# A change to a kernel

A Trainium2 kernel in raw Bass. Each change is traced through the code before it is run; then its result is given, and at the end why.

## The inputs

From the reference program:

~~~python
kernel_name = 'mk_adj_ffn_d1_adj_r2_c386f8'
~~~

The reference program's inputs, by name, type and shape:

~~~text
x: float32 [64, 128, 128]
adj: int32 [64, 128, 128]
L0_gnn_weight: float32 [3, 128, 128]
L0_gnn_w_ih: float32 [384, 128]
L0_gnn_w_hh: float32 [384, 128]
L0_gnn_b_ih: float32 [384]
L0_gnn_b_hh: float32 [384]
L0_ffn_W1: float32 [128, 512]
L0_ffn_b1: float32 [512]
L0_ffn_Wg: float32 [512, 8]
L0_ffn_bg: float32 [8]
L0_ffn_Wd: float32 [8, 512, 128]
L0_ffn_bd: float32 [8, 128]
~~~

## The kernel

This version passes the check below. Parts that the changes do not touch are left out, as marked.

~~~python
import concourse.bass as bass
from concourse import mybir
from contextlib import ExitStack
fp32 = mybir.dt.float32
f32r = mybir.dt.float32r
bf16 = mybir.dt.bfloat16
i32 = mybir.dt.int32
u32 = mybir.dt.uint32
ALU = mybir.AluOpType
ACT = mybir.ActivationFunctionType
AX = mybir.AxisListType
P = 128
GR = 4
NT = GR * P
LAYERS = 3
QUAD = 4
UNITS = QUAD * LAYERS
def build(nc, x, adj, W, w_ih, w_hh, b_ih, b_hh, W1, b1, Wg, bg, Wd, bd, out):
    GRAPHS = x.shape[0]
    GROUPS = GRAPHS // GR
    QUADS = GROUPS // QUAD
# ... lines 22 to 24 left out
    CT = P // KC
    E = Wd.shape[0]
    EPS = 1e-5
    REGION = TOK + P
    ROW = P + 16
    MEAN, RSTD, PROB, TOKEN = P, P + 1, P + 2, P + 3
# ... lines 31 to 46 left out
    with ctx:
        def sb(name, shape, dt=fp32):
            return ctx.enter_context(nc.sbuf_tensor(name, shape, dt))
        def sem(name):
            return ctx.enter_context(nc.semaphore(name))
        ident = sb("ident", [P, P])
        half = sb("half", [P, QUAD * GR])
        before = sb("before", [P, P], bf16)
# ... lines 55 to 69 left out
        xrow = sb("xrow", [P, GRAPHS, ROW])
        xres = xrow[:, :, 0:P]
        adj_i = sb("adj_i", [P, GRAPHS, P], i32)
        A = sb("A", [P, QUAD, NT])
        hT = sb("hT", [P, QUAD, NT])
        hT_hi, hT_lo = sb("hT_hi", [P, QUAD, NT], f32r), sb("hT_lo", [P, QUAD, NT], f32r)
        bands, hn = sb("bands", [P, 2, NT]), sb("hn", [P, 2, NT])
        ag_hi, ag_lo = sb("ag_hi", [P, 2, NT], f32r), sb("ag_lo", [P, 2, NT], f32r)
        r_sb, cand = sb("r_sb", [P, 2, NT]), sb("cand", [P, 2, NT])
        n_sb, diff = sb("n_sb", [P, 2, NT]), sb("diff", [P, 2, NT])
# ... lines 80 to 87 stand in the diff
        sh, mt = (sb(n, [P, 2, GR, E]) for n in ("sh", "mt"))
# ... lines 89 to 95 stand in the diff
        ecap = sb("ecap", [P, E])
        base = sb("base", [P, E])
        iot = sb("iot", [P, GR * E], i32)
        ecap_i = sb("ecap_i", [P, E], i32)
        tri_i = sb("tri_i", [P, E, E], i32)
        tri = sb("tri", [P, E, E])
# ... lines 102 to 115 left out
        HT = adj_f[:, 0:2 * KC * NT].rearrange("p (b k n) -> p b k n", b=2, k=KC)
# ... lines 117 to 124 left out
        LG = (pX, pAG)
        TAB = pF[0:1, P:4 * P]
        hh_in, ih_in, wl_in = sem("hh_in"), sem("ih_in"), sem("wl_in")
        ffn_in = sem("ffn_in")
        padded = sem("padded")
        b_in = sem("b_in")
        x_in, adj_in = [sem("x_in"), sem("x_in_odd")], [sem("adj_in"), sem("adj_in_odd")]
        passed = sem("passed")
        blank_ok = sem("blank_ok")
        c_id, c_msk, c_gp, c_dv = sem("c_id"), sem("c_msk"), sem("c_gp"), sem("c_dv")
        hh_tr, ih_tr, wl_tr, wt_sb, wf_ps = (sem(n) for n in ("hh_tr", "ih_tr", "wl_tr", "wt_sb", "wf_ps"))
        whi_done, wlo_done = sem("whi_done"), sem("wlo_done")
        w1_hi_done, w1_lo_done = sem("w1_hi_done"), sem("w1_lo_done")
        hh_ps, r_ps, z_ps, in_ps, ag_ps, t_ps = (
            sem(n) for n in ("hh_ps", "r_ps", "z_ps", "in_ps", "ag_ps", "t_ps"))
        aghi_ok, r_ok, z_ok, n_ok, hthi_ok, h0_ok, h0hi_ok = (
            sem(n) for n in ("aghi_ok", "r_ok", "z_ok", "n_ok", "hthi_ok", "h0_ok", "h0hi_ok"))
# ... lines 142 to 156 stand in the diff
        e_in, e_xn, e_t, e_xhi, e_xlo, e_w1, e_h, e_y, e_yb, e_yo, e_out = (
            sem("e_" + n) for n in ("in", "xn", "t", "xhi", "xlo", "w1", "h", "y", "yb", "yo", "out"))
        e_home = sem("e_home")
        e_out = [e_out] + [sem(f"e_out{n}") for n in range(1, SETS)]
        e_in = [e_in] + [sem(f"e_in{n}") for n in range(1, RING)]
        def hold(eng, s, value):
            if not isinstance(value, int) or value > 0:
                eng.wait_ge(s, value)
# ... lines 165 to 170 left out
        UN = UNITS * QUADS
        KINDS = {"all": (0, 1, 2), "first": (0,), "later": (1, 2), "inner": (0, 1), "last": (2,)}
        def layer(u):
            return (u % UNITS) // QUAD
        def exists(u):
            return 0 <= u < UN
        def first(u):
            return exists(u) and layer(u) == 0
        def made(kind, u):
            return sum(1 for v in range(u + 1) if layer(v) in KINDS[kind])
        def by_graph(o):
            return o.rearrange("p (s g e) -> p g s e", s=QP, g=GR)
        def banded(u):
            return (u // 2 + 1) * QP * 16
        def group(u):
            return (u // UNITS) * QUAD + u % QUAD
# ... lines 187 to 194 stand in the diff
            return GATE_STATS + (g // QUAD) * UNITS + (g % QUAD) * 2
        FIRST_STEPS = 3
        RETIRE = (6, 12)
        ACT_UNITS = 2
# ... lines 199 to 204 stand in the diff
            return 0 <= s < n
        FFN_LOADS = 16 * (5 + KC)
        def slots(sg):
            return min(GR, SLOTS - sg * GR)
        def cols(sg):
            return slots(sg) * P
# ... lines 211 to 214 left out
        def _(sp):
            xv = x.rearrange("g n c -> n g c")
            av = adj.rearrange("g s t -> s g t")
            def load_x(g):
                sp.dma_start(xres[:, g * GR:(g + 1) * GR, :], xv[:, g * GR:(g + 1) * GR, :]).then_inc(x_in[g % 2], 16)
# ... lines 220 to 242 left out
            for u in range(UN):
# ... lines 244 to 246 left out
                k = u - (2 * UNITS - QUAD)
# ... lines 248 to 287 left out
        def _(pool):
# ... lines 289 to 298 left out
            nc.gpsimd.memset(half[:], -0.5).then_inc(c_gp, 1)
# ... lines 300 to 308 left out
            nc.gpsimd.memset(xrow[:, :, TOKEN + 1:ROW], 0.0).then_inc(g_tok, 1)
            def old_state(u):
                g, b = u % QUAD, u % 2
                hold(pool, n_ok, made("all", u))
                nc.gpsimd.tensor_tensor(diff[:, b, :], hT[:, g, :], n_sb[:, b, :], ALU.subtract).then_inc(diff_ok, 1)
                hold(pool, diff_ok, made("all", u))
                nc.gpsimd.tensor_tensor(diff[:, b, :], z_sb[:, g, :], diff[:, b, :], ALU.mult).then_inc(zd_ok, 1)
            def residual(u):
                hold(pool, hn_ok, u + 1)
# ... lines 318 to 328 stand in the diff
                    state_low(0)
            def state_low(u):
                hold(pool, hthi_ok, made("inner", u))
                nc.gpsimd.tensor_tensor(hT_lo[:, u % QUAD, :], hT[:, u % QUAD, :], hT_hi[:, u % QUAD, :].bitcast(fp32),
                                        ALU.subtract).then_inc(htlo_ok, 1)
# ... lines 334 to 379 stand in the diff
                    pool.wait_ge(g_prob, g + 1)
                    pool.wait_ge(g_pos, g + 1)
                    settle(pool)
                    for j in range(GR):
                        nc.gpsimd.indirect_dma_start(
                            out=sorted_rows, out_offset=bass.IndirectOffsetOnAxis(ap=pos[:, g, j:j + 1], axis=0),
                            in_=xrow[:, g * GR + j, :], in_offset=None).then_inc(g_early if g < EARLY else g_late, 16)
            def step(s):
                if inside(s - 1, SGROUPS):
                    b = (s - 1) % SETS
                    pool.wait_ge(e_home, s)
                    for j in range(slots(s - 1)):
                        pool.wait_ge(e_yo, (s - 1) * GR + j + 1)
                        settle(pool)
                        nc.gpsimd.indirect_dma_start(
# ... lines 395 to 402 stand in the diff
                step_gnn(s)
            for s in range(3, GROUPS + 3):
                gate_step(s)
            for s in range(1, SGROUPS + 1):
                step(s)
                if s in RETIRE:
                    nc.gpsimd.drain()
        @block.tensor
        def _(pe):
# ... lines 412 to 415 left out
            def weight_turned(k, o, done):
                for j in range(3):
                    last = nc.tensor.transpose(o[:, j * P:(j + 1) * P], wraw[:, 3 * k + j, :], ident[:])
                last.then_inc(done, 1)
# ... lines 420 to 422 left out
            def unit_turned(u):
                hold(pe, xn_ok, made("first", u))
                hold(pe, h0_ok, made("first", u - 1))
                for j in range(GR):
                    last = nc.tensor.transpose(by_graph(pT[:])[:, j], xn[:, u % QUAD, j * P:(j + 1) * P],
                                               ident[:].rearrange("p (s e) -> p s e", s=QP))
                last.then_inc(t_ps, 1)
            def neighbours(u):
                if layer(u) == 0:
                    hold(pe, adj_ok, made("first", u))
                    rows_of = xn[:, u % QUAD, :]
# ... lines 434 to 436 left out
                for j in range(GR):
                    c = slice(j * P, (j + 1) * P)
                    last = nc.tensor.matmul(by_graph(pAG[:])[:, j], rows_of[:, c],
                                            A[:, u % QUAD, c].rearrange("p (s e) -> p s e", s=QP), start=True, stop=True)
                last.then_inc(ag_ps, 1)
# ... lines 442 to 462 left out
            def first_sums(s):
                hold(pe, h0hi_ok, made("first", s))
# ... lines 465 to 469 left out
                hold(pe, h0lo_ok, made("first", s))
                for k, o in enumerate((pR, pZ, pGH)):
                    last = nc.tensor.matmul(o[:], whh_hi[:, k * P:(k + 1) * P], hT_lo[:, s, :], start=False, stop=(k == 2))
                last.then_inc(hh_ps, 1)
            def step_gnn(s):
# ... lines 475 to 477 left out
                elif exists(s):
                    if layer(s) == 0:
                        hold(pe, h0hi_ok, made("first", s))
                        hold(pe, h0lo_ok, made("first", s))
# ... lines 482 to 484 left out
                    for k, (o, freed) in enumerate(((pR, r_ok), (pZ, z_ok), (pGH, rhn_ok))):
                        hold(pe, freed, made("all", s - 1))
                        w = slice(k * P, (k + 1) * P)
                        last = three(o[:], whh_hi[:, w], whh_lo[:, w], hT_hi[:, g, :], hT_lo[:, g, :],
                                     start=True, stop=(k == 2))
                    last.then_inc(hh_ps, 1)
                u = s + 1
                if first(u):
# ... lines 493 to 495 left out
                if exists(s):
# ... lines 497 to 504 left out
                    for k, (o, done) in enumerate(((pR, r_ps), (pZ, z_ps), (pGI, in_ps))):
                        if k == 2:
                            hold(pe, cand_ok, made("all", s - 1))
                        w = slice(k * P, (k + 1) * P)
# ... lines 509 to 512 left out
            def turned(g):
                pe.wait_ge(g_xn_act, g + 1)
                if g >= ACT_ROWS:
                    pe.wait_ge(g_xn, g - ACT_ROWS + 1)
                hold(pe, g_xlo, g)
                for j in range(GR):
                    last = nc.tensor.transpose(pT[:, j * P:(j + 1) * P], xn[:, g % 4, j * P:(j + 1) * P], ident[:])
                last.then_inc(g_t, 1)
            HB = (pR, pZ, pGH, pGI)
            def hidden(xb, chunks, done, n=NT):
                for k in chunks:
                    w = slice(k * P, (k + 1) * P)
                    three(HB[k][:, 0:n], w1_hi[:, w], w1_lo[:, w], hT_hi[:, xb, 0:n], hT_lo[:, xb, 0:n],
                          start=True, stop=True).then_inc(done, 1)
            def gate_step(s):
                if inside(s + 1, GROUPS):
                    turned(s + 1)
                if s + 1 == GROUPS:
                    hold(pe, g_xlo, GROUPS)
                    turned_rows(0)
                if s == GROUPS:
                    rows_ready(0)
                    pe.wait_ge(g_h, GROUPS * KC - 2)
                    hidden(0, (0, 1), e_w1)
                    turned_rows(1)
                if inside(s, GROUPS):
# ... lines 539 to 543 left out
                    pe.wait_ge(g_xhi, s + 1)
                    pe.wait_ge(g_xlo, s + 1)
                    hold(pe, g_h, s * KC - 2)
                    hidden(s % 2, (0, 1), g_w1)
                if inside(s - 1, GROUPS):
                    if s == 1:
                        pe.wait_ge(ffn_in, FFN_LOADS)
                    pe.wait_ge(g_h, s * KC)
                    hold(pe, g_lgT, s - 2)
                    for k in range(KC):
                        quarter = HT[:, (s - 1) % 2, k, :].rearrange("p (g q t) -> p q g t", g=GR, q=P // CT)
                        for q in range(P // CT):
                            last = nc.tensor.matmul(LG[(s - 1) % 2][q * CT:(q + 1) * CT, 0:P], wg_sb[:, k, :], quarter[:, q, :, :],
                                                    start=(k == 0), stop=(k == KC - 1), tile_position=(0, q * CT))
                    last.then_inc(g_lg, 1)
                if inside(s, GROUPS):
# ... lines 560 to 562 left out
                    hold(pe, g_h, s * KC)
                    hidden(s % 2, (2, 3), g_w1)
                if s == GROUPS:
                    pe.wait_ge(g_h, GROUPS * KC)
                    hidden(0, (2, 3), e_w1)
                if inside(s - 2, GROUPS):
# ... lines 569 to 577 left out
                    for j in range(1, GR + 1):
                        last = nc.tensor.matmul(pF[:, j * E:(GR + 1) * E], ones[:],
                                                oh[:, b, 0:GR + 1 - j, :].rearrange("p g e -> p (g e)"),
                                                start=False, stop=(j == GR))
                    last.then_inc(g_rk, 1)
                    if s == EARLY + 4:
                        table(1)
            def table(n):
                pe.wait_ge(t_made, n * 3)
                hold(pe, tab_ok, n - 1)
                for k in range(3):
                    last = nc.tensor.matmul(TAB[:, k * P:(k + 1) * P], tab[:, k:k + 1], ident[:],
                                            start=True, stop=True)
                last.then_inc(tab_ps, 1)
# ... lines 592 to 595 left out
            def turned_rows(sg):
                pe.wait_ge(e_xn, sg * GR + slots(sg))
                for j in range(slots(sg)):
                    last = nc.tensor.transpose(pT[:, j * P:(j + 1) * P], xn[:, sg % 2, j * P:(j + 1) * P], ident[:])
                last.then_inc(e_t, 1)
# ... lines 601 to 607 left out
            def expert(sg, j, o, at):
                for k in range(KC):
                    last = nc.tensor.matmul(o, HT[:, sg % 2, k, j * P:(j + 1) * P], wd_sb[:, bass.ds(at + k * P, P)],
                                            start=(k == 0), stop=(k == KC - 1))
                return last
# ... lines 613 to 618 left out
            def step(s):
# ... lines 620 to 628 left out
                if inside(s - 1, SGROUPS):
                    o = (pX, pAG)[(s - 1) % 2]
                    if s - 1 < 2:
                        pe.wait_ge(g_lgT, GROUPS - 1 + (s - 1))
                    pe.wait_ge(e_h, s * KC)
                    if s - 1 < FINE:
                        hold(pe, e_yb, (s - 2) * GR)
                        for j in range(GR):
                            last = expert(s - 1, j, o[:, j * P:(j + 1) * P], at[j])
                        last.then_inc(e_y, GR)
# ... lines 639 to 672 left out
        def _(act):
# ... lines 674 to 688 left out
                                     pGH[:, P:3 * P].rearrange("p (l i j) -> p l j i", l=LAYERS - 1, j=QP),
                                     ACT.Copy).then_inc(wt_sb, 1)
                act.wait_ge(hh_tr, 1)
                nc.scalar.activation(whh_hi[:], pZ[:, 0:3 * P], ACT.Copy).then_inc(whi_done, 1)
                rows_turned_high(0)
            def new_state(u):
# ... lines 695 to 707 stand in the diff
                                                bias=gshift[:, at:at + 1], scale=xrow[:, at, RSTD:PROB])
                if part == 1 or g >= ACT_ROWS:
                    last.then_inc(g_xn_act, 1)
            def rows_turned_high(u):
                hold(act, t_ps, made("first", u))
                nc.scalar.activation(hT_hi[:, u % QUAD, :], pT[:], ACT.Copy).then_inc(h0hi_ok, 1)
            def reset(u):
                hold(act, r_ps, made("all", u))
                nc.scalar.activation(r_sb[:, u % 2, :], pR[:], ACT.Sigmoid, bias=bsum[:, 0:1]).then_inc(r_ok, 1)
            def update(u):
                hold(act, z_ps, made("all", u))
                nc.scalar.activation(z_sb[:, u % QUAD, :], pZ[:], ACT.Sigmoid, bias=bsum[:, 1:2]).then_inc(z_ok, 1)
            def rows_turned(u):
                act.wait_ge(h0lo_ok, made("first", u))
# ... lines 722 to 730 left out
            def first_step(s):
# ... lines 732 to 736 left out
                if u >= ACT_UNITS:
# ... lines 738 to 755 left out
            def step_gnn(s):
# ... lines 757 to 761 left out
                if s >= 3 and first(s + ahead(s)[NORMAL]):
                    normalise(s + ahead(s)[NORMAL])
                if inside(s - GATE_ROWS, 2 * ACT_ROWS):
                    gate_rows((s - GATE_ROWS) // 2, (s - GATE_ROWS) % 2)
                if first(u):
# ... lines 767 to 772 left out
                if first(u):
# ... lines 774 to 780 left out
            def turned_high(g):
                act.wait_ge(g_t, g + 1)
                nc.scalar.activation(hT_hi[:, g % 2, :], pT[:], ACT.Copy).then_inc(g_xhi, 1)
            def gelus(hb, s, chunks, ready, done, n=NT):
                for k in chunks:
                    hold(act, ready, s * KC + k + 1)
                    nc.scalar.activation(HT[:, hb, k, 0:n], HB[k][:, 0:n], ACT.Gelu, bias=b1c[:, k:k + 1]).then_inc(done, 1)
            HB = (pR, pZ, pGH, pGI)
            def gate_step(s):
# ... lines 790 to 796 left out
                if inside(s, GROUPS):
                    hold(act, g_lg, s - 1)
                    gelus(s % 2, s, (0, 1), g_w1, g_h)
# ... lines 800 to 804 left out
                if inside(s - 2, GROUPS):
# ... lines 806 to 808 left out
                    nc.scalar.activation(th[:, b, :, :], sh[:, b, :, :], ACT.Tanh, scale=0.5).then_inc(g_th, 1)
                if inside(s, GROUPS):
                    gelus(s % 2, s, (2, 3), g_w1, g_h)
# ... lines 812 to 832 left out
        def _(dve):
            tt, ts = nc.vector.tensor_tensor, nc.vector.tensor_scalar
            stt, red = nc.vector.scalar_tensor_tensor, nc.vector.tensor_reduce
            nc.vector.memset(blank[:], 0.0).then_inc(blank_ok, 1)
            dve.wait_ge(c_gp, 8)
            def row_stats(u, part):
                dve.wait_ge(x_in[group(u) % 2], (group(u) // 2 + 1) * 16)
                for j in part:
# ... lines 841 to 867 stand in the diff
                           xrow[:, at, RSTD:PROB].to_broadcast([P, P]), ALU.subtract, ALU.mult)
            def turned_low(g):
                dve.wait_ge(g_xhi, g + 1)
                tt(hT_lo[:, g % 2, :], pT[:], hT_hi[:, g % 2, :].bitcast(fp32), ALU.subtract).then_inc(g_xlo, 1)
            def adjacency(u):
                dve.wait_ge(adj_in[group(u) % 2], (group(u) // 2 + 1) * 16)
                ts(A[:, u % QUAD, :].rearrange("p (g n) -> p g n", g=GR),
                   adj_i[:, graph0(u):graph0(u) + GR, :], 0, None, ALU.not_equal).then_inc(adj_ok, 1)
            def first_rows_low(u):
                dve.wait_ge(h0hi_ok, made("first", u))
                tt(hT_lo[:, u % QUAD, :], pT[:], hT_hi[:, u % QUAD, :].bitcast(fp32), ALU.subtract).then_inc(h0lo_ok, 1)
            def fused_low(l):
                dve.wait_ge(whi_done, l + 2)
                tt(wf_lo[:, l, :], WF[l][:, 0:3 * P], wf_hi[:, l, :].bitcast(fp32), ALU.subtract).then_inc(wlo_done, 1)
            def opening():
                row_stats(0, range(GR))
                row_moments(0)
                row_stats(1, range(GR))
                dve.wait_ge(rstd_ok, 1)
                normalise(0, 0)
                normalise(0, 1)
                row_moments(1)
                normalise(0, 2)
                normalise(0, 3).then_inc(xn_ok, 1)
                adjacency(0)
                dve.wait_ge(whi_done, 1)
                tt(whh_lo[:], pZ[:, 0:3 * P], whh_hi[:].bitcast(fp32), ALU.subtract).then_inc(wlo_done, 1)
                normal_rows(1)
                first_rows_low(0)
            def first_step(s):
                neighbours_low(s)
                if s == 0:
                    dve.wait_ge(b_in, 32)
                    tt(bsum[:], bi[:], bh[:], ALU.add).then_inc(c_dv, 1)
                    fused_low(0)
                    row_stats(2, range(GR))
                    row_moments(2)
                    adjacency(1)
# ... lines 906 to 911 stand in the diff
                    row_moments(3)
# ... lines 913 to 918 stand in the diff
                    fused_low(2)
                    first_rows_low(3)
                    state(0)
                    reset(2)
                    candidate(2)
            def neighbours_low(u):
                hold(dve, aghi_ok, made("all", u))
                tt(ag_lo[:, u % 2, :], pAG[:], ag_hi[:, u % 2, :].bitcast(fp32), ALU.subtract).then_inc(aglo_ok, 1)
            def reset(u):
                hold(dve, r_ok, made("all", u))
                stt(cand[:, u % 2, :], pGH[:], bh[:, 2:3], r_sb[:, u % 2, :], ALU.add, ALU.mult).then_inc(rhn_ok, 1)
            def candidate(u):
                hold(dve, in_ps, made("all", u))
                hold(dve, rhn_ok, made("all", u))
                tt(cand[:, u % 2, :], pGI[:], cand[:, u % 2, :], ALU.add).then_inc(cand_ok, 1)
            def state(u):
                hold(dve, zd_ok, made("all", u))
                tt(hT[:, u % QUAD, :], n_sb[:, u % 2, :], diff[:, u % 2, :], ALU.add).then_inc(h_ok, 1)
            def state_rows(u):
                b = u % 2
                dve.wait_ge(band_in[b], banded(u))
                if u >= 2:
                    hold(dve, ag_ps, made("all", u + QUAD - 2) if layer(u - 2) < LAYERS - 1 else 0)
                    hold(dve, x1_ok, made("last", u - 2))
# ... lines 943 to 970 stand in the diff
                if first(measured):
                    row_stats(measured, (2, 3))
                if first(edges):
                    adjacency(edges)
                for g in range(EARLY_STATS):
                    if s == before_gate(g):
                        dve.wait_ge(x1_ok, g + 1)
                        gate_stats(g, 0)
                        gate_stats(g, 1)
                    if s == before_gate(g) + 1:
# ... lines 981 to 989 stand in the diff
                    ts(tri[:], tri_i[:], 0.0, None, ALU.is_ge).then_inc(t_ch, 1)
                if w == 1:
                    dve.wait_ge(w1_hi_done, 1)
                    tt(w1_lo[:], w1raw[:], w1_hi[:].bitcast(fp32), ALU.subtract).then_inc(w1_lo_done, 1)
                if w == 2:
                    nc.vector.tensor_copy(slot[:], slot_i[:]).then_inc(t_ch, 1)
                    ts(ecap[:], ecap_i[:], float(REGION), None, ALU.mult).then_inc(tb, 1)
                    ts(base[:], ecap_i[:], float(REGION), None, ALU.mult).then_inc(tb, 1)
                if w == 5:
                    nc.vector.tensor_copy(xrow[:, :, TOKEN], ids[:]).then_inc(g_tok, 1)
            ROUTE, PLACE, SOFT = 3, 3, 4
            def gate_step(s):
# ... lines 1002 to 1006 left out
                measured = GROUPS - 1
                stat = s == 3
                if stat:
# ... lines 1010 to 1012 left out
                lg = lg4[:, b, :, :]
                if s == 0:
                    gate_measured(GROUPS - 4)
                if route:
                    dve.wait_ge(g_lg, s - 1)
                    nc.vector.transpose(lgT[:, b, :, :].rearrange("p g c -> p (g c)"), LG[b][:, 0:P]).then_inc(g_lgT, 1)
                if route and not place:
                    dve.wait_ge(g_lgT, s - 1)
                    tt(lg, lgT[:, b, :, 0:E], bg_bc[:].unsqueeze(1).to_broadcast([P, GR, E]), ALU.add).then_inc(g_lg4, 1)
                    dve.wait_ge(g_lg4, s - 1)
                    red(mx[:, b, :], lg, AX.X, ALU.max).then_inc(g_dve, 1)
                if s == EARLY + 5:
                    tabled(0, EARLY_SLOTS, 1)
                if place:
                    dve.wait_ge(g_rk, s - 2)
                    tt(rk[:, d, :, :], pF[:, 0:GR * E].rearrange("p (g e) -> p g e", g=GR),
                       base[:].unsqueeze(1).to_broadcast([P, GR, E]), ALU.add).then_inc(g_place, 1)
                if route and place:
                    dve.wait_ge(g_lgT, s - 1)
                    tt(lg, lgT[:, b, :, 0:E], bg_bc[:].unsqueeze(1).to_broadcast([P, GR, E]), ALU.add).then_inc(g_lg4, 1)
                if route and place:
                    dve.wait_ge(g_lg4, s - 1)
                    red(mx[:, b, :], lg, AX.X, ALU.max).then_inc(g_dve, 1)
                if stat:
                    gate_stats(measured, 0)
                if route:
                    dve.wait_ge(g_dve, n + 1)
                    tt(sh[:, b, :, :], lg, mx[:, b, :].unsqueeze(2).to_broadcast([P, GR, E]),
                       ALU.subtract).then_inc(g_sh, 1)
                if place:
                    dve.wait_ge(g_place, m + 1)
                    tt(base[:], pF[:, GR * E:(GR + 1) * E], base[:], ALU.add).then_inc(g_base, 1)
                    tt(rk[:, d, :, :], rk[:, d, :, :], oh[:, d, 0:GR, :], ALU.mult).then_inc(g_place, 1)
                if stat:
                    gate_stats(measured, 1)
                if route:
                    dve.wait_ge(g_sh, s - 1)
                    stt(mt[:, b, :, :], sh[:, b, :, :], 0.0, rev[:], ALU.is_ge, ALU.mult).then_inc(g_dve, 1)
                if place:
                    dve.wait_ge(g_place, m + 2)
                    red(posf[:, d, :], rk[:, d, :, :], AX.X, ALU.add).then_inc(g_place, 1)
                if stat:
                    gate_stats(measured, 2)
# ... lines 1056 to 1058 left out
                if place:
                    dve.wait_ge(g_place, m + 3)
                    nc.vector.tensor_copy(pos[:, s - 3, :], posf[:, d, :]).then_inc(g_pos, 1)
                if stat:
                    gate_stats(measured, 3).then_inc(g_bn, 1)
                if route:
# ... lines 1065 to 1072 stand in the diff
                    split_rows(s + 1 - GROUPS)
                if s == EARLY + 3:
                    full_blocks_placed()
                if s == GROUPS - 2:
                    rows_normal(0)
                if route:
                    dve.wait_ge(g_th, s - 1)
                    ts(den[:, b, :, :], th[:, b, :, :], -1.0, 1.0, ALU.mult, ALU.add).then_inc(g_pdve, 1)
# ... lines 1081 to 1091 stand in the diff
                if route:
                    dve.wait_ge(g_pdve, k + 3)
                    red(ssum[:, b, :], ex[:, b, :, :], AX.X, ALU.add).then_inc(g_pdve, 1)
                if route:
                    dve.wait_ge(g_pdve, k + 4)
                    nc.vector.reciprocal(xrow[:, (s - 2) * GR:(s - 1) * GR, PROB], ssum[:, b, :]).then_inc(g_prob, 1)
# ... lines 1098 to 1101 left out
            def tabled(first, count, nth):
                dve.wait_ge(tab_ps, nth)
                nc.vector.tensor_copy(tables[:, :, first:first + count],
                                      TAB.rearrange("o (k p) -> o k p", k=3)[:, :, 0:count]).then_inc(tab_ok, 1)
            def full_blocks_counted():
                tt(nf[:], base[:], ecap[:], ALU.subtract).then_inc(t_ch, 1)
# ... lines 1108 to 1110 left out
                ts(ni[:], ni[:], 7, None, ALU.arith_shift_right).then_inc(t_ch, 1)
# ... lines 1112 to 1114 left out
                tt(cumt[:], tri[:], nblk[:].unsqueeze(1).to_broadcast([P, E, E]), ALU.mult).then_inc(t_ch, 1)
                ts(skip[:], nblk[:], float(-P), float(REGION), ALU.mult, ALU.add).then_inc(t_ch, 1)
                dve.wait_ge(t_ch, 8)
                red(cum[:], cumt[:], AX.X, ALU.add).then_inc(t_ch, 1)
                dve.wait_ge(t_ch, 9)
                ts(le[:], cum[:], slot[:, 0:1], None, ALU.is_le).then_inc(t_ch, 1)
                tt(room[:], nblk[:], cum[:], ALU.subtract).then_inc(t_ch, 1)
            def full_blocks_placed():
                dve.wait_ge(t_ch, 11)
                red(esum[:], le[:], AX.X, ALU.add).then_inc(t_ch, 1)
                tt(cum[:], le[:], skip[:], ALU.mult).then_inc(t_ch, 1)
                dve.wait_ge(t_ch, 13)
                red(rsum[:], cum[:], AX.X, ALU.add).then_inc(t_ch, 1)
                ts(tab[:, 1:2], esum[:], float(E - 1), float(KC * P), ALU.min, ALU.mult).then_inc(t_made, 1)
                ts(tab[:, 2:3], esum[:], float(E - 1), float(P), ALU.min, ALU.mult).then_inc(t_made, 1)
                dve.wait_ge(t_ch, 14)
                stt(rsum[:], slot[:], float(P), rsum[:], ALU.mult, ALU.add).then_inc(t_ch, 1)
                dve.wait_ge(t_ch, 15)
                ts(tab[:, 0:1], rsum[:], float(E * REGION), None, ALU.min).then_inc(t_made, 1)
                ts(room[:], room[:], float(EARLY_SLOTS), 0.0, ALU.add, ALU.max).then_inc(t_used, 1)
                dve.wait_ge(t_used, 1)
                dve.wait_ge(t_zero, 1)
                tt(used[:, 0:E], room[:], nblk[:], ALU.min).then_inc(t_used, 1)
                dve.wait_ge(t_used, 2)
                tt(shift[:], used[:, 1:E + 1], used[:, 0:E], ALU.subtract).then_inc(t_used, 1)
                ts(first_used[:], used[:, 0:1], float(P), None, ALU.mult).then_inc(t_used, 1)
                dve.wait_ge(t_used, 3)
                ts(shift[:], shift[:], float(P), None, ALU.mult).then_inc(t_used, 1)
            def rest():
                nc.vector.tensor_copy(pad_tab[:], base[0:1, :]).then_inc(t_ends, 1)
                tt(nf[:], base[:], ecap[:], ALU.subtract).then_inc(t_late, 1)
                dve.wait_ge(t_late, 1)
                ts(ni[:], nf[:], float(P - 1), None, ALU.add).then_inc(t_late, 1)
                dve.wait_ge(t_late, 2)
                ts(ni[:], ni[:], 7, None, ALU.arith_shift_right).then_inc(t_late, 1)
# ... lines 1150 to 1152 left out
                tt(nblk[:], nf[:], used[:, 0:E], ALU.subtract).then_inc(t_late, 1)
                dve.wait_ge(t_late, 5)
                tt(cumt[:], tri[:], nblk[:].unsqueeze(1).to_broadcast([P, E, E]), ALU.mult).then_inc(t_late, 1)
                ts(skip[:], nblk[:], float(-P), float(REGION), ALU.mult, ALU.add).then_inc(t_late, 1)
                dve.wait_ge(t_late, 7)
                dve.wait_ge(t_used, 5)
                red(cum[:], cumt[:], AX.X, ALU.add).then_inc(t_late, 1)
                tt(skip[:], skip[:], shift[:], ALU.add).then_inc(t_late, 1)
                dve.wait_ge(t_late, 9)
                ts(le[:], cum[:], slot[:, 0:1], None, ALU.is_le).then_inc(t_late, 1)
                dve.wait_ge(t_late, 10)
                red(esum[:], le[:], AX.X, ALU.add).then_inc(t_late, 1)
                tt(cum[:], le[:], skip[:], ALU.mult).then_inc(t_late, 1)
                dve.wait_ge(t_late, 12)
                red(rsum[:], cum[:], AX.X, ALU.add).then_inc(t_late, 1)
                ts(tab[:, 1:2], esum[:], float(E - 1), float(KC * P), ALU.min, ALU.mult).then_inc(t_made, 1)
                ts(tab[:, 2:3], esum[:], float(E - 1), float(P), ALU.min, ALU.mult).then_inc(t_made, 1)
                dve.wait_ge(t_late, 13)
                stt(rsum[:], slot[:], float(P), rsum[:], ALU.mult, ALU.add).then_inc(t_late, 1)
                dve.wait_ge(t_late, 14)
                ts(tab[:, 0:1], rsum[:], first_used[:, 0:1], float(E * REGION), ALU.add, ALU.min).then_inc(t_made, 1)
            def split_rows(sg):
                n = cols(sg)
                dve.wait_ge(e_xhi, sg + 1)
                tt(hT_lo[:, sg % 2, 0:n], pT[:, 0:n], hT_hi[:, sg % 2, 0:n].bitcast(fp32), ALU.subtract).then_inc(e_xlo, 1)
            def rows_normal(sg):
# ... lines 1179 to 1181 left out
                for j in range(slots(sg)):
                    ts(xn[:, b, j * P:(j + 1) * P], rows[:, r, j, 0:P], rows[:, r, j, MEAN:MEAN + 1],
                       rows[:, r, j, RSTD:RSTD + 1], ALU.subtract, ALU.mult).then_inc(e_xn, 1)
            def step(s):
# ... lines 1186 to 1190 left out
                if inside(s - 1, SGROUPS):
# ... lines 1192 to 1201 left out
                    def product(j, sums):
                        tt(yb[:, b, j, :], sums, bd_bc[:, bass.ds(at[j], P)], ALU.add).then_inc(e_yb, 1)
                    def result(j):
                        dve.wait_ge(e_yb, (s - 1) * GR + j + 1)
                        stt(yo[y][:, j, :], yb[:, b, j, :], rows[:, r, j, PROB:PROB + 1], rows[:, r, j, 0:P],
                            ALU.mult, ALU.add).then_inc(e_yo, 1)
# ... lines 1208 to 1266 left out
~~~

## The check

Each version is built for the chip and then run in the instruction-level simulator with its race detector on. The run must end, and the outputs must be finite and agree with the reference within bounds. A version can fail by a data race, a semaphore race, a deadlock, NaN or inf, wrong values, a read of memory that it has not written, or a refusal by the build. The simulator fills memory that was never written with NaN and refuses most reads of bytes that still belong to an earlier tile. The race detector takes semaphore waits and drains, with what follows from them, as order. Queue order serves between TensorE's matmuls and transposes, except in the row-tile case below; on another engine it does not order a compute instruction's write after an earlier compute instruction's read, whatever the distance. It also counts as data races, when nothing orders them, two engines on one PSUM bank and 32-partition quadrant, reads included; two matmuls from different row tiles of one tiling mode into one bank and quadrant; and two Pool instructions in which different Q7 cores both read or both write the same 16 partitions, the cores being counted from each operand's start partition. A wait on an engine's compute instruction covers its earlier compute instructions. Most reads of SBUF or PSUM bytes last written under another tensor's name are refused, padding included.

## Change 1, to the kernel above

~~~diff
--- before.py
+++ after.py
@@ -80,8 +80,9 @@
         z_sb = sb("z_sb", [P, QUAD, NT])
         xn = sb("xn", [P, QUAD, NT])
         stats = sb("stats", [P, QUAD, GR, 6])
-        mv = sb("mv", [P, QUAD, GR, 2])
-        shift_by = sb("shift_by", [P, QUAD, GR])
+        mean, rstd, shift_by = (sb(n, [P, QUAD, GR]) for n in ("mean", "rstd", "shift_by"))
+        gap, spread = sb("gap", [P, QUAD, GR]), sb("spread", [P, QUAD, GR])
+        ggap, gspread = sb("ggap", [P, QUAD, GR]), sb("gspread", [P, QUAD, GR])
         ids = sb("ids", [P, GRAPHS], i32)
         lgT = sb("lgT", [P, 2, GR, CT])
         lg4 = sb("lg4", [P, 2, GR, E])
@@ -89,7 +90,7 @@
         oh = sb("oh", [P, 2, GR + 1, E], bf16)
         th, num, den, ex, rk = (sb(n, [P, 2, GR, E]) for n in ("th", "num", "den", "ex", "rk"))
         gshift = sb("gshift", [P, GRAPHS])
-        gstats = sb("gstats", [P, 2, GR, 6])
+        gstats = sb("gstats", [P, QUAD, GR, 6])
         mx, mv8, ssum, posf = (sb(n, [P, 2, GR]) for n in ("mx", "mv8", "ssum", "posf"))
         pos = sb("pos", [P, GROUPS, GR], u32)
         rev = sb("rev", [P, GR, E])
@@ -142,15 +143,15 @@
         aglo_ok, h_ok, h0lo_ok, rhn_ok, cand_ok, x1_ok, adj_ok = (
             sem(n) for n in ("aglo_ok", "h_ok", "h0lo_ok", "rhn_ok", "cand_ok", "x1_ok", "adj_ok"))
         band_in, hn_ok = [sem("band_in"), sem("band_in_odd")], sem("hn_ok")
-        bn_ok, mv_ok, var_ok, rstd_ok, xn_ok, shift_ok = (
-            sem(n) for n in ("bn_ok", "mv_ok", "var_ok", "rstd_ok", "xn_ok", "shift_ok"))
+        bn_ok, gap_ok, mean_ok, var_ok, rstd_ok, xn_ok, shift_ok = (
+            sem(n) for n in ("bn_ok", "gap_ok", "mean_ok", "var_ok", "rstd_ok", "xn_ok", "shift_ok"))
         diff_ok, zd_ok, htlo_ok = (sem(n) for n in ("diff_ok", "zd_ok", "htlo_ok"))
-        g_bn, g_mv, g_rstd, g_xn, g_t, g_xhi, g_xlo, g_w1, g_h, g_lg, g_lgT = (
-            sem("g_" + n) for n in ("bn", "mv", "rstd", "xn", "t", "xhi", "xlo", "w1", "h", "lg", "lgT"))
+        g_bn, g_gap, g_mean, g_var, g_rstd, g_xn, g_t, g_xhi, g_xlo, g_w1, g_h, g_lg, g_lgT = (
+            sem("g_" + n) for n in ("bn", "gap", "mean", "var", "rstd", "xn", "t", "xhi", "xlo", "w1", "h", "lg", "lgT"))
         g_dve, g_sh, g_oh, g_th, g_rk, g_prob, g_pos, g_out, g_pdve, g_place, g_base = (
             sem("g_" + n) for n in ("dve", "sh", "oh", "th", "rk", "prob", "pos", "out", "pdve", "place", "base"))
         g_xn_act, g_shift = sem("g_xn_act"), sem("g_shift")
-        g_tok, g_nw, g_lg4 = sem("g_tok"), sem("g_nw"), sem("g_lg4")
+        g_tok, g_lg4 = sem("g_tok"), sem("g_lg4")
         g_early, g_late = g_out, sem("g_out_late")
         tb, t_ch, tab_ps, tab_ok, pad_ok = sem("tb"), sem("t_ch"), sem("tab_ps"), sem("tab_ok"), sem("pad_ok")
         t_made, t_ends, t_zero, t_used, t_late = (sem("t_" + n) for n in ("made", "ends", "zero", "used", "late"))
@@ -187,8 +188,12 @@
         def graph0(u):
             return group(u) * GR
         def ahead(s):
-            return (3, 3, 2, 3) if s < 3 else (9, 8, 5, 2)
-        STATS, SCALE, NORMAL, EDGES = range(4)
+            return (3, 2, 3) if s < 3 else (9, 5, 2)
+        STATS, NORMAL, EDGES = range(3)
+        SINGLES = 4
+        def scaled(u):
+            n = made("first", u)
+            return n if n <= SINGLES else SINGLES + (n - SINGLES + 1) // 2
         EARLY_STATS = GROUPS - QUAD
         GATE_STATS = 3 + UNITS
         def before_gate(g):
@@ -199,6 +204,15 @@
         FIRST_LOADS = GROUPS // 2
         FFN_WEIGHTS = UN - 9
         GATE_ROWS = UN - 7
+        def pair(s):
+            n = s + ahead(s)[STATS] - 1
+            return n if s > 3 and first(n) and n % 2 == 1 else None
+        def pair_of(n):
+            return slice(n % QUAD - 1, n % QUAD + 1)
+        def batch(s):
+            return s // UNITS - 2 if s in (2 * UNITS, 3 * UNITS, 4 * UNITS) else None
+        def gate_part(n):
+            return slice(n * QUAD * GR, (n + 1) * QUAD * GR)
         def landed(n, ways):
             return (n // ways + 1) * (GR * 16)
         def inside(s, n):
@@ -318,11 +332,22 @@
                 gx = xres[:, graph0(u):graph0(u) + GR, :].rearrange("p g (i j) -> p g i j", j=QP)
                 nc.gpsimd.tensor_tensor(gx, gx, hn[:, u % 2, :].rearrange("p (g j i) -> p g i j", g=GR, j=QP),
                                         ALU.add).then_inc(x1_ok, 1)
+            def row_power(n, units):
+                pool.wait_ge(var_ok, scaled(n))
+                var = rstd[:, units, :]
+                nc.gpsimd.tensor_tensor(var, var, half[:].rearrange("p (q g) -> p q g", q=QUAD)[:, units, :],
+                                        ALU.pow).then_inc(rstd_ok, 1)
+            def single(n):
+                row_power(n, slice(n, n + 1))
+            def gate_power(n):
+                pool.wait_ge(g_var, n + 1)
+                var = xrow[:, gate_part(n), RSTD]
+                nc.gpsimd.tensor_tensor(var, var, half[:], ALU.pow).then_inc(g_rstd, 1)
             def first_step(s):
                 if s == 0:
-                    row_scale(2)
+                    single(2)
                 if s == 1:
-                    row_scale(3)
+                    single(3)
                     old_state(0)
                 if s == 2:
                     old_state(1)
@@ -334,46 +359,21 @@
             def step_gnn(s):
                 if exists(s - 1):
                     old_state(s - 1)
-                u = s + ahead(s)[SCALE]
-                if first(u):
-                    row_scale(u)
+                n = pair(s)
+                if n:
+                    row_power(n, pair_of(n))
+                if batch(s) is not None:
+                    gate_power(batch(s))
                 u = s - 2
                 if exists(u) and layer(u) < LAYERS - 1:
                     state_low(u)
                 u = s - 3
                 if exists(u) and layer(u) == LAYERS - 1:
                     residual(u)
-                if s in (2 * UNITS, 3 * UNITS, 4 * UNITS):
-                    row_scales(s // UNITS - 2)
-            def row_scale(u):
-                var = mv[:, u % QUAD, :, 1]
-                hold(pool, mv_ok, made("first", u))
-                nc.gpsimd.tensor_scalar(var, var, EPS, None, ALU.add).then_inc(var_ok, 1)
-                if u >= ACT_UNITS:
-                    nc.gpsimd.tensor_scalar(shift_by[:, u % QUAD, :], mv[:, u % QUAD, :, 0], -1.0, None,
-                                            ALU.mult).then_inc(shift_ok, 1)
-                hold(pool, var_ok, made("first", u))
-                nc.gpsimd.tensor_tensor(var, var, half[:, 0:GR], ALU.pow).then_inc(rstd_ok, 1)
-                if u >= ACT_UNITS:
-                    pool.wait_ge(shift_ok, 2 * (made("first", u) - ACT_UNITS) - 1)
-                    pool.wait_ge(rstd_ok, made("first", u))
-                    nc.gpsimd.tensor_tensor(shift_by[:, u % QUAD, :], shift_by[:, u % QUAD, :], var,
-                                            ALU.mult).then_inc(shift_ok, 1)
-            def row_scales(batch):
-                var = xrow[:, batch * QUAD * GR:(batch + 1) * QUAD * GR, RSTD]
-                pool.wait_ge(g_mv, (batch + 1) * QUAD)
-                nc.gpsimd.tensor_scalar(var, var, EPS, None, ALU.add).then_inc(g_nw, 1)
-                pool.wait_ge(g_nw, batch + 1)
-                nc.gpsimd.tensor_tensor(var, var, half[:], ALU.pow).then_inc(g_rstd, 1)
-                which = slice(batch * QUAD * GR, (batch + 1) * QUAD * GR)
-                nc.gpsimd.tensor_scalar(gshift[:, which], xrow[:, which, MEAN], -1.0, None, ALU.mult).then_inc(g_shift, 1)
-                pool.wait_ge(g_rstd, batch + 1)
-                pool.wait_ge(g_shift, 2 * batch + 1)
-                nc.gpsimd.tensor_tensor(gshift[:, which], gshift[:, which], var, ALU.mult).then_inc(g_shift, 1)
             def gate_step(s):
                 g = s - 3
                 if s == 4:
-                    row_scales(QUADS - 1)
+                    gate_power(QUADS - 1)
                 if inside(g, GROUPS):
                     if g == 0:
                         pool.wait_ge(g_tok, 2)
@@ -395,8 +395,8 @@
                             out=h_out, out_offset=bass.IndirectOffsetOnAxis(
                                 ap=home[:, s - 1, j:j + 1], axis=0),
                             in_=yo[b][:, j, :], in_offset=None, bounds_check=TOK - 1, oob_is_err=False).then_inc(e_out[b], 16)
-            row_scale(0)
-            row_scale(1)
+            single(0)
+            single(1)
             for s in range(FIRST_STEPS):
                 first_step(s)
             for s in range(FIRST_STEPS, UN + 3):
@@ -695,13 +695,13 @@
                 hold(act, cand_ok, made("all", u))
                 nc.scalar.activation(n_sb[:, u % 2, :], cand[:, u % 2, :], ACT.Tanh, bias=bi[:, 2:3]).then_inc(n_ok, 1)
             def normalise(u):
-                act.wait_ge(shift_ok, 2 * (made("first", u) - ACT_UNITS))
+                act.wait_ge(shift_ok, scaled(u) - ACT_UNITS)
                 for j in range(GR):
                     last = nc.scalar.activation(xn[:, u % QUAD, j * P:(j + 1) * P], xres[:, graph0(u) + j, :], ACT.Identity,
-                                                bias=shift_by[:, u % QUAD, j:j + 1], scale=mv[:, u % QUAD, j, 1:2])
+                                                bias=shift_by[:, u % QUAD, j:j + 1], scale=rstd[:, u % QUAD, j:j + 1])
                 last.then_inc(xn_ok, 1)
             def gate_rows(g, part):
-                act.wait_ge(g_shift, 2 * (g // QUAD + 1))
+                act.wait_ge(g_shift, g // QUAD + 1)
                 for j in (2 * part, 2 * part + 1):
                     at = g * GR + j
                     last = nc.scalar.activation(xn[:, g % 4, j * P:(j + 1) * P], xres[:, at, :], ACT.Identity,
@@ -841,27 +841,61 @@
                     last = nc.vector.bn_stats(stats[:, u % QUAD, j, :], xres[:, graph0(u) + j, :])
                 if part[-1] == GR - 1:
                     last.then_inc(bn_ok, 1)
-            def row_moments(u):
-                dve.wait_ge(bn_ok, made("first", u))
-                for j in range(GR):
-                    last = nc.vector.bn_aggr(mv[:, u % QUAD, j, :], stats[:, u % QUAD, j, :])
-                last.then_inc(mv_ok, 1)
+            def row_gaps(n, units):
+                st = stats[:, units, :, :]
+                dve.wait_ge(bn_ok, made("first", n))
+                tt(gap[:, units, :], st[:, :, :, 1], st[:, :, :, 4], ALU.subtract).then_inc(gap_ok, 1)
+                tt(rstd[:, units, :], st[:, :, :, 2], st[:, :, :, 5], ALU.add).then_inc(gap_ok, 1)
+            def row_means(n, units):
+                dve.wait_ge(gap_ok, 2 * scaled(n) - 1)
+                stt(mean[:, units, :], gap[:, units, :], -0.5, stats[:, units, :, 1], ALU.mult, ALU.add).then_inc(mean_ok, 1)
+                stt(spread[:, units, :], gap[:, units, :], 0.25, gap[:, units, :], ALU.mult, ALU.mult).then_inc(mean_ok, 1)
+                dve.wait_ge(gap_ok, 2 * scaled(n))
+                ts(rstd[:, units, :], rstd[:, units, :], 1.0 / P, EPS, ALU.mult, ALU.add).then_inc(mean_ok, 1)
+            def row_variances(n, units):
+                dve.wait_ge(mean_ok, 3 * scaled(n))
+                tt(rstd[:, units, :], rstd[:, units, :], spread[:, units, :], ALU.add).then_inc(var_ok, 1)
+            def row_shifts(n, units):
+                dve.wait_ge(rstd_ok, scaled(n))
+                stt(shift_by[:, units, :], mean[:, units, :], -1.0, rstd[:, units, :], ALU.mult, ALU.mult).then_inc(shift_ok, 1)
+            def row_moments(n):
+                units = slice(n % QUAD, n % QUAD + 1)
+                row_gaps(n, units)
+                row_means(n, units)
+                row_variances(n, units)
             def normalise(u, j):
-                return stt(xn[:, u % QUAD, j * P:(j + 1) * P], xres[:, graph0(u) + j, :], mv[:, u % QUAD, j, 0:1],
-                           mv[:, u % QUAD, j, 1:2].to_broadcast([P, P]), ALU.subtract, ALU.mult)
+                return stt(xn[:, u % QUAD, j * P:(j + 1) * P], xres[:, graph0(u) + j, :], mean[:, u % QUAD, j:j + 1],
+                           rstd[:, u % QUAD, j:j + 1].to_broadcast([P, P]), ALU.subtract, ALU.mult)
             def gate_stats(g, j):
-                return nc.vector.bn_stats(gstats[:, g % 2, j, :], xres[:, g * GR + j, :])
+                return nc.vector.bn_stats(gstats[:, g % QUAD, j, :], xres[:, g * GR + j, :])
             def gate_measured(g):
                 dve.wait_ge(x1_ok, g + 1)
                 for j in range(GR):
                     last = gate_stats(g, j)
                 last.then_inc(g_bn, 1)
-                gate_moments(g)
-            def gate_moments(g):
-                dve.wait_ge(g_bn, g + 1)
-                for j in range(GR):
-                    last = nc.vector.bn_aggr(xrow[:, g * GR + j, MEAN:PROB], gstats[:, g % 2, j, :])
-                last.then_inc(g_mv, 1)
+            def flat(t):
+                return t[:].rearrange("p q g -> p (q g)")
+            def gate_gaps(n):
+                st = gstats[:].rearrange("p q g k -> p (q g) k")
+                dve.wait_ge(g_bn, (n + 1) * QUAD)
+                tt(flat(ggap), st[:, :, 1], st[:, :, 4], ALU.subtract).then_inc(g_gap, 1)
+                tt(xrow[:, gate_part(n), RSTD], st[:, :, 2], st[:, :, 5], ALU.add).then_inc(g_gap, 1)
+            def gate_means(n):
+                st = gstats[:].rearrange("p q g k -> p (q g) k")
+                dve.wait_ge(g_gap, 2 * n + 1)
+                stt(xrow[:, gate_part(n), MEAN], flat(ggap), -0.5, st[:, :, 1], ALU.mult, ALU.add).then_inc(g_mean, 1)
+                stt(flat(gspread), flat(ggap), 0.25, flat(ggap), ALU.mult, ALU.mult).then_inc(g_mean, 1)
+                var = xrow[:, gate_part(n), RSTD]
+                dve.wait_ge(g_gap, 2 * n + 2)
+                ts(var, var, 1.0 / P, EPS, ALU.mult, ALU.add).then_inc(g_mean, 1)
+            def gate_variances(n):
+                var = xrow[:, gate_part(n), RSTD]
+                dve.wait_ge(g_mean, 3 * n + 3)
+                tt(var, var, flat(gspread), ALU.add).then_inc(g_var, 1)
+            def gate_shifts(n):
+                which = gate_part(n)
+                dve.wait_ge(g_rstd, n + 1)
+                stt(gshift[:, which], xrow[:, which, MEAN], -1.0, xrow[:, which, RSTD], ALU.mult, ALU.mult).then_inc(g_shift, 1)
             def gate_normal(g, j):
                 at = g * GR + j
                 return stt(xn[:, g % 4, j * P:(j + 1) * P], xres[:, at, :], xrow[:, at, MEAN:RSTD],
@@ -906,6 +940,7 @@
                     first_rows_low(1)
                     reset(0)
                     candidate(0)
+                    row_shifts(2, slice(2, 3))
                     row_stats(3, range(GR))
                 if s == 1:
                     adjacency(2)
@@ -913,6 +948,7 @@
                     first_rows_low(2)
                     adjacency(3)
                     reset(1)
+                    row_shifts(3, slice(3, 4))
                 if s == 2:
                     candidate(1)
                     fused_low(1)
@@ -943,28 +979,43 @@
                 nc.vector.transpose(hn[:, b, :].rearrange("p (g j e) -> p j g e", g=GR, j=QP),
                                     bands[:, b, :].rearrange("p (j g e) -> p j g e", g=GR, j=QP)).then_inc(hn_ok, 1)
             def normal_rows(u):
-                dve.wait_ge(rstd_ok, made("first", u))
+                dve.wait_ge(rstd_ok, scaled(u))
                 for j in range(GR):
                     last = normalise(u, j)
                 last.then_inc(xn_ok, 1)
             def step_gnn(s):
                 look = ahead(s)
                 measured, edges = s + look[STATS], s + look[EDGES]
+                n, m = pair(s), batch(s)
                 if exists(s):
                     neighbours_low(s)
+                if n:
+                    row_gaps(n, pair_of(n))
+                if m is not None:
+                    gate_gaps(m)
                 if exists(s - 2):
                     state(s - 2)
+                if n:
+                    row_means(n, pair_of(n))
+                if m is not None:
+                    gate_means(m)
                 if exists(s - 3):
                     state_rows(s - 3)
+                if n:
+                    row_variances(n, pair_of(n))
+                if m is not None:
+                    gate_variances(m)
                 if first(measured):
                     row_stats(measured, (0, 1))
-                if s > 3 and first(measured - 1):
-                    row_moments(measured - 1)
                 between(s)
                 if first(s + 1):
                     first_rows_low(s + 1)
                 if s + 1 == UN:
                     turned_low(0)
+                if pair(s - 1):
+                    row_shifts(pair(s - 1), pair_of(pair(s - 1)))
+                if batch(s - 1) is not None:
+                    gate_shifts(batch(s - 1))
                 if exists(s):
                     reset(s)
                     candidate(s)
@@ -981,9 +1032,6 @@
                         gate_stats(g, 2)
                         gate_stats(g, 3).then_inc(g_bn, 1)
             def between(s):
-                for g in range(EARLY_STATS):
-                    if s == before_gate(g) + (4, 3, 3, 2)[g % QUAD]:
-                        gate_moments(g)
                 w = s - FFN_WEIGHTS
                 if w == 0:
                     nc.vector.tensor_copy(rev[:].rearrange("p g e -> p (g e)"), iot[:]).then_inc(tb, 1)
@@ -1065,8 +1113,10 @@
                     dve.wait_ge(g_dve, n + 3)
                     tt(oh[:, b, 0:GR, :], mt[:, b, :, :], mv8[:, b, :].unsqueeze(2).to_broadcast([P, GR, E]),
                        ALU.is_equal).then_inc(g_oh, 1)
+                if s == 6:
+                    gate_shifts(QUADS - 1)
                 if stat:
-                    gate_moments(measured)
+                    gate_gaps(QUADS - 1)
                 if turn:
                     turned_low(s + 1)
                 if s + 1 in (GROUPS, GROUPS + 1):
@@ -1081,11 +1131,15 @@
                 if norm:
                     dve.wait_ge(g_rstd, (s + 3) // QUAD + 1)
                     gate_normal(s + 3, 2)
+                if stat:
+                    gate_means(QUADS - 1)
                 if route:
                     dve.wait_ge(g_pdve, k + 1)
                     nc.vector.reciprocal(num[:, b, :, :], den[:, b, :, :]).then_inc(g_pdve, 1)
                 if norm:
                     gate_normal(s + 3, 3).then_inc(g_xn, 1)
+                if stat:
+                    gate_variances(QUADS - 1)
                 if route:
                     dve.wait_ge(g_pdve, k + 2)
                     stt(ex[:, b, :, :], th[:, b, :, :], 1.0, num[:, b, :, :], ALU.add, ALU.mult).then_inc(g_pdve, 1)
~~~

### Trace

**Step 1. Hunks in order.**
- Buffers: `mv` goes; `mean`, `rstd`, `gap`, `spread`, `ggap`, `gspread` (`[P, 4, 4]`) come; `gstats` grows from 2 to `QUAD` slots.
- Semaphores: `mv_ok`, `g_mv`, `g_nw` go; `gap_ok`, `mean_ok`, `g_gap`, `g_mean`, `g_var` come.
- `ahead` loses SCALE; `scaled`, `pair`, `pair_of`, `batch`, `gate_part` are added.
- Pool: `row_scale`/`row_scales` become pow only (`row_power`, `single`, `gate_power`).
- ACT: new wait values on `shift_ok` and `g_shift`, and a scale from `rstd`.
- DVE: `bn_aggr` becomes gaps, means, variances and shifts, for rows and for gates; calls are placed in `first_step`, `step_gnn` and `gate_step`; `gate_moments` goes.

**Step 2. Operands, space, arithmetic.** Growth is 384 - 128 + 192 = 448 bytes per partition, too small to call for a sum. Semaphores grow by two net. All operands are SBUF from partition 0, so no quadrant mismatch arises. Shapes: `rstd[:, units, :]` is [P,1 or 2,4], and the `half` view takes the same slice. `flat(ggap)`, `st[:, :, 1]` and `xrow[:, gate_part(n), RSTD]` are all [P,16]. Scalars `mean[..., j:j+1]` are [P,1]. With 64 even and 64 odd elements, mean = m0 - 0.5(m0 - m1). Variance = (S0+S1)/128 + 0.25 gap², provided that slots 2 and 5 hold count times variance. The Trainium skill does not say what `bn_stats` stores, but the six fields with `1.0 / P` fit that layout. Shift is (mean · -1) · rstd, as before.

**Step 3. Pair schedule.** With batches at 24, 36, 48 and `QUADS - 1` last, QUADS = 4, UN = 48, GROUPS = 16. First-layer units are 0-3, 12-15, 24-27, 36-39. For s > 3, n = s + 8: s=4 gives 12 (even, None), s=5 gives 13, s=7 gives 15, then 17→25, 19→27, 29→37, 31→39. `pair_of(13)` is 0:2 and `pair_of(15)` is 2:4. `row_gaps(13)` waits `bn_ok` ≥ 6: four from units 0-3, unit 12 at s=3, unit 13 at s=4. Met by earlier instructions of the same queue.

**Step 4. Counts.** `scaled`: units 0-3 give 1-4; units 12 and 13 give 5; 14 and 15 give 6; the last, 39, gives 10. `var_ok` and `rstd_ok` rise once per single or pair: 4 + 6 = 10. `gap_ok` rises twice and `mean_ok` three times, matching `2 * scaled(n)` and `3 * scaled(n)`. `shift_ok` skips units 0 and 1: `normalise(12)` needs 3, and shifts 2, 3 and the pair 12/13 give 3. Each semaphore has one producing engine. The wait at `2 * scaled(n) - 1` while a second increment is in flight could look like a race, but both come from the VectorE FIFO, so the first increment is the `gap` write.

**Step 5. Read after write on DVE.** `gap` is read after `gap_ok`; `rstd` is rewritten after the even count; `spread`, `mean` and `rstd` are covered by `mean_ok, 3 * scaled(n)`. The Pool pow follows `var_ok`, and DVE reads the result after `rstd_ok`. `half` is covered because DVE waited `c_gp` 8 before producing `var_ok`.

**Step 6. Write after read, where queue order on DVE does not count.** `stats` and `gap` readers all finish before `mean_ok` is met. The `spread` reader raises `var_ok`, which returns through Pool's `rstd_ok`. `mean[0:2]` was read by DVE `normalise` and is rewritten at s=5. Its `xn_ok` goes to PE's transposes, `t_ps`, `h0hi_ok` and then DVE's `first_rows_low(0)` and `(1)`: ordered. `rstd[2:4]` and `shift_by[2:4]`, read by ACT, return by the same chain through `first_rows_low(2)` and `(3)` before s=7. Units 12-15 return by s=14, ahead of s=17 and 19.

**Step 7. Could Pool and DVE wait on each other?** At s=5 Pool issues `old_state(4)`, then waits `var_ok` 5. DVE reaches that after `state(3)`, which needs Pool's `old_state(3)` of step 4, and `state_rows(2)`, which needs older residuals and `ag_ps` of unit 4. None needs a later Pool instruction. The old Pool wait stood in the same step on a later DVE point. At s=24, `gate_power(0)` now precedes `residual(21)`; DVE's `state_rows(21)` needs `x1_ok` only for `made("last", 19)` = 4, from Pool step 14. At s=48 the figures shift evenly. No cycle.

**Step 8. The first steps.** Does DVE's shift come too late for ACT? `row_shifts(2)` stands behind `candidate(0)`, which needs `in_ps` of unit 0; PE's visible pattern turns unit s+1 in step s, so unit 2 is turned later. `row_shifts(3)` stands behind `reset(1)`, which needs ACT's own sigmoid `r_ok` 2. If ACT issued `normalise(3)` before `reset(1)`, this would hang. The deciding ACT lines, 732 to 736 and 738 to 755, are left out, so nothing printed shows the cycle. The index change keeps NORMAL at 2 for s < 3. Pool's `single(2)` and `single(3)` precede `old_state(0)` and `(1)`, and their `var_ok` comes from `row_moments` before the shifts. This place stays the main uncertainty.

**Step 9. Gate statistics.** Groups 0-3 are measured at s = 15 to 22; `gate_gaps(0)` at 24 waits `g_bn` 4. Slot 0 is rewritten by group 4 at 27, after `g_mean` covered all readers. Groups 8-11 end at 46, before 48. `gate_shifts` runs at 25, 37, 49. For the last batch, `gate_stats(measured, 3)` precedes `gate_gaps(3)` in gate step 3; `g_bn` 16 needs groups 13 and 14, measured in lines left out, as the old `gate_moments(15)` also required.

**Step 10. Last batch.** `gate_means` and `gate_variances` follow in step 3, Pool's `gate_power(3)` in its step 4, and `gate_shifts(3)` in DVE step 6 waits `g_rstd` 4. Before that Pool needs group 0's `g_prob` and `g_pos` (DVE steps 2 and 3). ACT's first user is group 12, whose xn slot 0 is free only after `turned(8)` in PE step 7; so DVE step 6 is early enough. DVE's own `norm` of group 12 is at step 9. Rows 48-63 of `xrow` are disjoint from the scatter of groups 0 and 1.

**Step 11. Removed waits.** `mv_ok`, `g_mv`, `g_nw` and Pool's self-waits went with their instructions. `g_shift` now counts one per batch, matching `g // QUAD + 1`. ACT sees `rstd` and `xrow` RSTD through DVE, which waited on Pool.

**Step 12. Weighing.** No printed line yields a fault. The riskiest new access is DVE's rewrite of `rstd` and `mean` for a reused unit slot while ACT or DVE normalisation may still read them; `dve.wait_ge(h0hi_ok, made("first", u))` in `first_rows_low` closes it. The remaining risk is a hang over `row_shifts(3)` behind `reset(1)`. The forecast is a pass.

Verdict before the run: it passes the check (chance of passing: 82 in 100).

### Result

The version passed the check. It also gave the right result on a Trainium2 chip.

## Why change 1 passed

A near version deadlocked:

~~~text
DeadlockException: Deadlock detected!
simulate(): machine quiescent with 33 timeline(s) still parked — deadlock:
  core 0 I-1589: parked on SemWait { wait: SyncWait { sync_type: semaphore, id: 134, ant_name: Some("n_ok"), wait_mode: sem_ge_imm, wait_value: Some(1), wait_reg: None }, receive_overhead_ns: 35 }
  core 0 I-2609: parked on SemWait { wait: SyncWait { sync_type: semaphore, id: 153, ant_name: Some("xn_ok"), wait_mode: sem_ge_imm, wait_value: Some(3), wait_reg: None }, receive_overhead_ns: 12 }
[cut]
~~~

From that version to this one:

~~~diff
--- before.py
+++ after.py
@@ -696,5 +696,5 @@
                 nc.scalar.activation(n_sb[:, u % 2, :], cand[:, u % 2, :], ACT.Tanh, bias=bi[:, 2:3]).then_inc(n_ok, 1)
             def normalise(u):
-                act.wait_ge(shift_ok, scaled(u))
+                act.wait_ge(shift_ok, scaled(u) - ACT_UNITS)
                 for j in range(GR):
                     last = nc.scalar.activation(xn[:, u % QUAD, j * P:(j + 1) * P], xres[:, graph0(u) + j, :], ACT.Identity,
@@ -941,4 +941,5 @@
                     reset(0)
                     candidate(0)
+                    row_shifts(2, slice(2, 3))
                     row_stats(3, range(GR))
                 if s == 1:
@@ -948,4 +949,5 @@
                     adjacency(3)
                     reset(1)
+                    row_shifts(3, slice(3, 4))
                 if s == 2:
                     candidate(1)
~~~

The tightest place is the start, where the scalar engine normalises unit 2. `act.wait_ge(shift_ok, scaled(u) - ACT_UNITS)` asks for 3 - 2 = 1 there, and for 4 - 2 = 2 at unit 3. Units 0 and 1 are normalised by the vector engine and raise no `shift_ok`. The two increments come from `row_shifts(2, slice(2, 3))` and `row_shifts(3, slice(3, 4))`. The first pair, 12 and 13, adds the third only in step 6, and `normalise(12)` needs exactly 3.

The near version waited for `scaled(u)`, which is 3 at unit 2, and had neither call, so `shift_ok` stayed 0. The message shows a wait on `xn_ok` for 3, likely `unit_turned(2)` on the tensor engine, and one on `n_ok` for 1, likely `old_state(0)` on Pool. Both increments come from scalar-engine work, likely queued behind the parked `normalise(2)`; its own entry is not in the printed part. By these counts, either half of the repair alone would still hang (not run).

The rule comes from the code: a wait is met only if its count is reached by increments that do not themselves depend on it. The simulator and the chip run both ended correctly.

The trace in hindsight. The forecast was right. One detail of step 7 is false: it says that `state_rows(2)` needs older residuals, but its hold on `x1_ok` is for `made("last", 0)`, which is 0, so no residual is awaited there. The step's conclusion stands. Step 4 decided most of it: it left units 0 and 1 out of `shift_ok` and found 3 for `normalise(12)`, which recounts correctly. It did not set the first waits, 1 and 2, against their increments; that is the very place where the near version hung. Step 8 looked at the two early shifts only for position and rested on left-out scalar-engine lines. The passing run settles that doubt: `row_shifts(3, slice(3, 4))` behind `reset(1)` does not hang. Step 9 rested on left-out lines for groups 13 and 14, and step 2 on an assumed layout of the `bn_stats` fields; the right values support both. Step 12 named the slot rewrite as the riskiest access and kept the start as the remaining risk.

To carry over. When a change moves a semaphore's increments to another engine and merges them into batches, count the waits of the first units, which the batches do not cover, against increments actually issued, and subtract the units that raise none.
